# A change to a kernel

A Trainium2 kernel in raw Bass. Each change is traced through the code before it is run; then its result is given, and at the end why.

## The inputs

From the reference program:

~~~python
kernel_name = 'mk_conv_preact_d4_conv_nchw16_r4_534e66'
~~~

The reference program's inputs, by name, type and shape:

~~~text
x: float32 [8, 16, 32, 32]
L0_conv_W: float32 [4, 4, 48, 48, 3, 3]
L0_conv_b: float32 [4, 4, 48]
L1_conv_K: float32 [3, 3, 16, 16]
L3_conv_W: float32 [4, 4, 48, 48, 3, 3]
L3_conv_b: float32 [4, 4, 48]
~~~

## The kernel

This version passes the check below.

~~~python
from contextlib import ExitStack
import numpy as np
import concourse.bass as bass
from concourse import mybir
F32 = mybir.dt.float32
F16 = mybir.dt.float16
ALU = mybir.AluOpType
ACT = mybir.ActivationFunctionType
AX = mybir.AxisListType
COLS, ROWS = 4, 4
N_GRID = COLS * ROWS
C = 16
RIGHT, UP, DOWN = range(3)
IMAGES, SIDE = 8, 32
HALVES = 2
NI = IMAGES // HALVES
PAIRS = SIDE // 2
PITCH = SIDE + 2
STORED = PAIRS + 1
PIX = PAIRS * SIDE
Q = 2 * C
TAPS = 6
W_SCALE = 256.0
GN_EPS = 1e-05
BANKS = 8
T_RING = 4
W_RING = 6
RAW_RING = 3
ACT_COPIES = {1: 2, 2: 1, 3: 1}
NOT_PACKED = ((1, 0), (1, 1), (3, 1), (3, 2), (3, 3))
COPIED_COLS = (0, COLS - 1)
ORDER = sorted(((c, r) for c in range(COLS) for r in range(ROWS)), key=lambda cr: (2 * cr[0] + cr[1], cr[0]))
def streams_in(c, r):
    if c == 0:
        return [DOWN]
    return [RIGHT] + [UP] * (r < ROWS - 1) + [DOWN] * (r > 0)
def streams_out(c, r):
    if c == COLS - 1:
        return [RIGHT] if r == ROWS - 1 else [DOWN]
    return [RIGHT] + [UP] * (r > 0) + [DOWN] * (r < ROWS - 1)
def copied(c, r):
    return [DOWN] if c in COPIED_COLS and DOWN in streams_out(c, r) else []
def target(c, r, stream):
    return {RIGHT: (c + 1, r), UP: (c + 1, r - 1), DOWN: (c, r + 1)}[stream]
ONE, TWO, TWO_PACKED, THREE, THREE_PACKED = range(5)
def scheme(c, r):
    plain = (c, r) in NOT_PACKED
    return {1: ONE, 2: TWO if plain else TWO_PACKED, 3: THREE if plain else THREE_PACKED}[len(streams_in(c, r))]
def places(c, r, stream):
    ins = streams_in(c, r)
    i = ins.index(stream)
    if len(ins) == 1:
        return [(0, 0, 0), (1, 1, 0), (0, 2, 0)]
    if len(ins) == 2:
        return [(0, i, 0), (1, 2 + i, 0)]
    return [(0, i, 0), (1, i, 1)]
def products(how):
    def taps(rows, plane, first):
        return [(rows, plane, tap % 2, tap // 2, first + tap) for tap in range(TAPS)]
    if how == ONE:
        return taps(3 * Q, 0, 0)
    if how == TWO:
        return taps(4 * Q, 0, 0) + taps(2 * Q, 0, TAPS)
    if how == TWO_PACKED:
        return taps(4 * Q, 0, 0) + [(4 * Q, 1, 0, dx, TAPS + dx) for dx in range(3)]
    if how == THREE:
        return taps(3 * Q, 0, 0) + taps(3 * Q, 1, 0) + taps(3 * Q, 0, TAPS)
    return taps(4 * Q, 0, 0) + [(3 * Q, 2, off, 0, 2 * TAPS + off) for off in range(2)] + taps(4 * Q, 1, TAPS)
WEIGHTS = {
    ONE: (3 * Q, TAPS, [(slice(2 * Q, 3 * Q), slice(0, TAPS), slice(0, TAPS))]),
    TWO: (4 * Q, TAPS, [(slice(0, 2 * Q), slice(0, TAPS), slice(TAPS, 2 * TAPS))]),
    TWO_PACKED: (4 * Q, TAPS, [(slice(2 * Q * off, 2 * Q * off + 2 * Q), slice(off, TAPS, 2), slice(TAPS, TAPS + 3))
                               for off in range(2)]),
    THREE: (3 * Q, TAPS, [(slice(0, 3 * Q), slice(0, TAPS), slice(TAPS, 2 * TAPS))]),
    THREE_PACKED: (4 * Q, 2 * TAPS + 2, [(slice(3 * Q, 4 * Q), slice(0, 2 * TAPS), slice(0, 2 * TAPS)),
                                         (slice(0, 3 * Q), slice(2 * TAPS, 2 * TAPS + 2), slice(2 * TAPS, 2 * TAPS + 2))]),
}
BLOCKS = 2 * TAPS + 2
TILES = {1: 4, 2: 2, 3: 1}
PACK_BANK = 0
PACK_FAR = 4
PACK_EARLY = 2
CONV = (-1, -1)
SETS = [("L0", c, r) for c, r in ORDER] + [("L1",) + CONV] + [("L3", c, r) for c, r in ORDER]
def set_shape(s):
    if s[0] == "L1":
        return 1, 1
    return len(streams_in(*s[1:])), len(streams_out(*s[1:]))
def scheme_of(s):
    return ONE if s[0] == "L1" else scheme(*s[1:])
def banks_of(n_out):
    return NI // TILES[n_out]
BOTH = None
def program_order():
    first, second = ([("cell", i, b) for i in range(n, n + N_GRID) for b in range(HALVES)] for n in (0, N_GRID + 1))
    return ([("norm", 0, BOTH)] + first + [("norm", 1, BOTH)] + [("conv", N_GRID, b) for b in range(HALVES)] +
            [("norm", 2, BOTH), ("gates", 2, BOTH), ("norm", 3, BOTH)] + second)
def jobs_of(st):
    return {"norm": 2, "gates": 1, "conv": 1}.get(st[0]) or banks_of(set_shape(SETS[st[1]])[1])
def build(nc, x, weights, biases, consts, out):
    with ExitStack() as ctx:
        def sb(name, shape, dt):
            return ctx.enter_context(nc.sbuf_tensor(name, shape, dt))
        def sem(name):
            return ctx.enter_context(nc.semaphore(name))
        res = sb("res", [128, HALVES, PIX], F32)
        inp = [[sb(f"inp{b}{r}", [128, NI, 2, STORED, PITCH], F16) for r in range(ROWS)] for b in range(HALVES)]
        cell_out = [[sb(f"cell_out{b}{k}", [128, NI, 2, STORED, PITCH], F16) for k in range(2)] for b in range(HALVES)]
        normed16 = [sb(f"normed16_{b}", [128, 2, STORED, PITCH], F16) for b in range(HALVES)]
        normed = sb("normed", [128, HALVES, PIX], F32)
        act_out = sb("act_out", [128, T_RING, PIX], F32)
        raw = sb("raw", [128, RAW_RING, BLOCKS * 3 * Q], F32)
        w16 = sb("w16", [128, W_RING, BLOCKS * 3 * Q], F16)
        shifts = {(b, r): sb(f"shifts{b}{r}", [3 * Q, NI, STORED, SIDE], F16) for b in range(HALVES) for r in range(1, ROWS - 1)}
        bias = sb("bias", [128, 2 * COLS * ROWS], F32)
        const = sb("const", [128, 257], F32)
        averager, partner, row_mask = const[:, 0:128], const[:, 128:256], const[:, 256:257]
        stat6 = sb("stat6", [128, HALVES, 6], F32)
        own = sb("own", [128, HALVES, 2], F32)
        mean, offset, share, var4, root, inverse, better, scale = (
            sb(name, [128, HALVES], F32) for name in
            ("mean", "offset", "share", "var4", "root", "inverse", "better", "scale"))
        rowsum = sb("rowsum", [128, HALVES, SIDE], F32)
        prod = sb("prod", [128, HALVES, PIX], F32)
        gate = sb("gate", [128, HALVES, PAIRS], F32)
        bank = [ctx.enter_context(nc.psum_tensor(f"bank{i}", [128, PIX], F32)) for i in range(BANKS)]
        x_loaded = [sem(f"x_loaded{b}") for b in range(HALVES)]
        consts_loaded = sem("consts_loaded")
        raw_loaded = [sem(f"raw_loaded{i}") for i in range(RAW_RING)]
        raw_scaled = sem("raw_scaled")
        raw_high = sem("raw_high")
        low_step = sem("low_step")
        weights_ready = sem("weights_ready")
        zeroed = sem("zeroed")
        sums_ready = sem("sums_ready")
        act_bank_read = sem("act_bank_read")
        dve_bank_read = sem("dve_bank_read")
        high_done = sem("high_done")
        cell_written = sem("cell_written")
        dve_step = sem("dve_step")
        stat_ready = sem("stat_ready")
        var_ready = sem("var_ready")
        root_ready = sem("root_ready")
        rowsum_ready = sem("rowsum_ready")
        high_split = sem("high_split")
        low_split = sem("low_split")
        dve_shifted = sem("dve_shifted")
        act_shifted = sem("act_shifted")
        dve_entered = sem("dve_entered")
        act_entered = sem("act_entered")
        stored = sem("stored")
        dve_shift_done = sem("dve_shift_done")
        act_shift_done = sem("act_shift_done")
        packed_early = sem("packed_early")
        packed = sem("packed")
        dve_moved = sem("dve_moved")
        act_moved = sem("act_moved")
        moved = {(b, r, s): sem(f"moved{b}_{r}_{s}") for b in range(HALVES) for r in range(ROWS) for s in range(3)}
        program = program_order()
        order = [(st, k) for st in program for k in range(jobs_of(st))]
        jobs = {st: [j for j, (o, _) in enumerate(order) if o == st] for st in program}
        emptied, counts = {}, {act_bank_read: 0, dve_bank_read: 0}
        for st in program:
            signal = act_bank_read if st[0] == "cell" else dve_bank_read
            for j in jobs[st]:
                counts[signal] += 1
                emptied[j] = (signal, counts[signal])
        norms = [st for st in program if st[0] == "norm"]
        feeds = {0: 0, 1: N_GRID, 3: N_GRID + 1}
        entries = [(i, b) for i in feeds.values() for b in range(HALVES)]
        halves = {b: [st for st in program if st[0] == "cell" and st[2] == b] for b in range(HALVES)}
        def moves(st):
            _, i, b = st
            _, c, r = SETS[i]
            outs = streams_out(c, r)
            tiles = TILES[len(outs)]
            source = cell_out[b][cell_no[st] % 2]
            each = NI // tiles
            found = []
            for s in sorted(outs, reverse=True):
                g = outs.index(s)
                tc, tr = target(c, r, s)
                if tc == COLS or s in copied(c, r):
                    continue
                together = len(streams_in(tc, tr)) == 3
                for part, quad, plane in places(tc, tr, s)[:1 if together else None]:
                    parts, planes = (slice(0, 2),) * 2 if together else (slice(part, part + 1), slice(plane, plane + 1))
                    for t in range(tiles):
                        for par in range(2):
                            p = 128 // tiles * t + Q * g + C * par
                            d = Q * quad + C * par
                            found.append((moved[b, tr, s], source[p:p + C, 0:each, parts, 0:PAIRS],
                                          inp[b][tr][d:d + C, t * each:t * each + each, planes, par:par + PAIRS]))
            return found
        def copies(st, engine):
            _, i, b = st
            _, c, r = SETS[i]
            outs = streams_out(c, r)
            tiles = TILES[len(outs)]
            each = NI // tiles
            source = cell_out[b][cell_no[st] % 2]
            found = []
            for s in copied(c, r):
                tc, tr = target(c, r, s)
                for n, (part, quad, plane) in enumerate(places(tc, tr, s)):
                    if (ACT_COPIES[len(streams_in(tc, tr))] == n) != (engine == "act"):
                        continue
                    for t in range(tiles):
                        p = 128 // tiles * t + Q * outs.index(s)
                        to = inp[b][tr][:, t * each:t * each + each, plane]
                        found.append(((to[Q * quad:Q * quad + Q, :, 1:STORED], source[p:p + Q, 0:each, part, 0:PAIRS]),
                                      (to[Q * quad:Q * quad + C], source[p:p + C, 0:each, part])))
            return found
        copiers = {"dve": (dve_shift_done, dve_moved), "act": (act_shift_done, act_moved)}
        cells = [st for st in program if st[0] == "cell"]
        cell_no = {st: n for b in range(HALVES) for n, st in enumerate(halves[b])}
        packing = [st for st in cells if scheme(*SETS[st[1]][1:]) in (TWO_PACKED, THREE_PACKED)]
        packed_at = {}
        for st in packing:
            n, (_, c, r) = program.index(st), SETS[st[1]]
            def newest(streams):
                sources = [{RIGHT: (c - 1, r), UP: (c - 1, r + 1), DOWN: (c, r - 1)}[s] for s in streams]
                return max(m for m, o in enumerate(program[:n])
                           if o[0] == "cell" and o[2] == st[2] and SETS[o[1]][1:] in sources)
            ins = streams_in(c, r)
            if len(ins) == 3:
                at = program[max(n - PACK_EARLY, newest(ins[:2]) + 2)]
                packed_at.setdefault((at, 0), []).append(("early", st))
                ins = ins[2:]
            near = newest(ins) > n - PACK_FAR
            at = program[n - (1 if near else 2)]
            soon = DOWN in ins and DOWN in copied(c, r - 1)
            packed_at.setdefault((at, 0 if soon else min(PACK_BANK, len(jobs[at]) - 1) + 1), []).append(("late", st))
        places_of = sorted(packed_at, key=lambda a: (program.index(a[0]), a[1]))
        late = [st for place in places_of for which, st in packed_at[place] if which == "late"]
        early = [st for place in places_of for which, st in packed_at[place] if which == "early"]
        pack_no = {st: n + 1 for n, st in enumerate(late)}
        early_no = {st: n + 1 for n, st in enumerate(early)}
        copying = [st for st in cells if copied(*SETS[st[1]][1:])]
        copy_no = {st: n + 1 for n, st in enumerate(copying)}
        totals = {}
        arrivals, left = {}, {}
        for st in cells:
            _, i, b = st
            _, c, r = SETS[i]
            if (c, r) != (0, 0):
                for s in streams_in(c, r):
                    arrivals[st, s] = []
                    if r and s in copied(c, r - 1) and s == DOWN:
                        above = next(o for o in halves[b] if SETS[o[1]] == (SETS[i][0], c, r - 1))
                        arrivals[st, s] += [(done, copy_no[above]) for _, done in copiers.values()]
                    else:
                        arrivals[st, s].append((moved[b, r, s], totals[b, r, s]))
            for s in streams_out(c, r):
                tc, tr = target(c, r, s)
                n = len([m for m in moves(st) if m[0] is moved[b, tr, s]]) if tc < COLS else 0
                if n:
                    totals[b, tr, s] = totals.get((b, tr, s), 0) + 16 * n
                    left.setdefault(st, []).append((moved[b, tr, s], totals[b, tr, s]))
            if st in copy_no:
                left.setdefault(st, []).extend((done, copy_no[st]) for _, done in copiers.values())
        def written(st):
            return emptied[jobs[st][-1]][1]
        block = ctx.enter_context(nc.Block())
        @block.sync
        def _(sp):
            def load_weights(i):
                rows, blocks, _ = WEIGHTS[scheme_of(SETS[i])]
                width = blocks * set_shape(SETS[i])[1] * Q
                if i >= RAW_RING:
                    sp.wait_ge(weights_ready, i - RAW_RING + 1)
                sp.dma_start(raw[0:rows, i % RAW_RING, 0:width], weights[i, 0:rows, 0:width]).then_inc(
                    raw_loaded[i % RAW_RING], 16)
            for b in range(HALVES):
                sp.dma_start(res[:, b, :], x[b]).then_inc(x_loaded[b], 16)
            sp.dma_start(const[:, :], consts).then_inc(consts_loaded, 16)
            sp.dma_start(bias[:, :], biases).then_inc(consts_loaded, 16)
            for i in range(RAW_RING):
                load_weights(i)
            ahead = RAW_RING
            for st in cells:
                sp.wait_ge(cell_written, written(st))
                for signal, source, to in moves(st):
                    sp.dma_start(to, source).then_inc(signal, 16)
                while st[2] == 0 and ahead < len(SETS) and ahead <= st[1] + RAW_RING:
                    load_weights(ahead)
                    ahead += 1
            for b in range(HALVES):
                sp.dma_start(out[b], res[:, b, :]).then_inc(stored, 16)
            sp.wait_ge(stored, 16 * HALVES)
        @block.gpsimd
        def _(pool):
            for b in range(HALVES):
                last = pool.memset(normed16[b][:, :, :, :], 0.0)
            last.then_inc(zeroed, 1)
            for b in range(HALVES):
                for r in range(ROWS):
                    pool.memset(inp[b][r][:, :, 0, 0:STORED:PAIRS, :], 0.0)
                    last = pool.memset(inp[b][r][:, :, 1, 0:STORED:PAIRS, :], 0.0)
            last.then_inc(zeroed, 1)
            for b in range(HALVES):
                for k in range(2):
                    for part in range(2):
                        pool.memset(cell_out[b][k][:, :, part, :, 0:PITCH:PITCH - 1], 0.0)
                        last = pool.memset(cell_out[b][k][:, :, part, PAIRS, 1:1 + SIDE], 0.0)
            last.then_inc(zeroed, 1)
            n_lows = 0
            for i, s in enumerate(SETS):
                rows, blocks, lows = WEIGHTS[scheme_of(s)]
                m = set_shape(s)[1] * Q
                width = blocks * m
                slot = i % W_RING
                f = raw[0:rows, i % RAW_RING, 0:width]
                pool.wait_ge(raw_loaded[i % RAW_RING], 16 * (i // RAW_RING + 1))
                if i >= W_RING:
                    kind = "conv" if SETS[i - W_RING][0] == "L1" else "cell"
                    pool.wait_ge(sums_ready, jobs[kind, i - W_RING, HALVES - 1][-1] + 1)
                if i:
                    pool.wait_ge(weights_ready, i)
                pool.tensor_scalar(f, f, W_SCALE, None, ALU.mult).then_inc(raw_scaled, 1)
                pool.wait_ge(raw_scaled, i + 1)
                pool.tensor_copy(w16[0:rows, slot, 0:width], f).then_inc(raw_high, 1)
                pool.wait_ge(raw_high, i + 1)
                f, w = (v.rearrange("p (k m) -> p k m", m=m) for v in (raw[:, i % RAW_RING, 0:blocks * m],
                                                                       w16[:, slot, 0:BLOCKS * m]))
                for n, (lanes, loaded, to) in enumerate(lows):
                    if n:
                        n_lows += 1
                        low.then_inc(low_step, 1)
                        pool.wait_ge(low_step, n_lows)
                    low = pool.tensor_tensor(w[lanes, to], f[lanes, loaded], w[lanes, loaded], ALU.subtract)
                low.then_inc(weights_ready, 1)
        @block.tensor
        def _(pe):
            def conv(st, k):
                _, i, b = st
                n_in, n_out = set_shape(SETS[i])
                m, tiles = n_out * Q, TILES[n_out]
                r = 0 if st[0] == "conv" else SETS[i][2]
                steps = products(scheme_of(SETS[i]))
                j = jobs[st][k]
                for n, (rows, plane, off, dx, block_no) in enumerate(steps):
                    if k == 0 and st in pack_no and plane == 1 and steps[n - 1][1] != 1:
                        pe.wait_ge(packed, pack_no[st])
                    for t in range(tiles):
                        p, image = 128 // tiles * t, t * len(jobs[st]) + k
                        source = shifts[b, r][0:rows, image] if plane == 2 else inp[b][r][0:rows, image, plane]
                        last = pe.matmul(bank[j % BANKS][p:p + m, :],
                                         w16[0:rows, i % W_RING, block_no * m:block_no * m + m],
                                         source[:, off:off + PAIRS, dx:dx + SIDE],
                                         start=n == 0, stop=n == len(steps) - 1)
                last.then_inc(sums_ready, 1)
            pe.wait_ge(consts_loaded, 32)
            for j, (st, k) in enumerate(order):
                kind, i, b = st
                if j >= BANKS:
                    pe.wait_ge(*emptied[j - BANKS])
                if kind == "norm":
                    pe.wait_ge(stat_ready, 2 * i + k + 1)
                    pe.matmul(bank[j % BANKS][:, 0:HALVES], averager, share[:, :] if k else own[:, :, 0],
                              start=True, stop=True).then_inc(sums_ready, 1)
                elif kind == "gates":
                    pe.wait_ge(rowsum_ready, 1)
                    pe.matmul(bank[j % BANKS][:, 0:HALVES * SIDE], partner, rowsum[:, :, :].rearrange("p b x -> p (b x)"),
                              start=True, stop=True).then_inc(sums_ready, 1)
                else:
                    if k == 0:
                        pe.wait_ge(zeroed, 2)
                        pe.wait_ge(weights_ready, i + 1)
                        if (i, b) not in entries:
                            for s in streams_in(*SETS[i][1:]):
                                for signal, count in arrivals[st, s]:
                                    pe.wait_ge(signal, count)
                            if st in early_no:
                                pe.wait_ge(packed_early, early_no[st])
                    if (i, b) in entries:
                        n = NI * entries.index((i, b)) + TILES[set_shape(SETS[i])[1]] * (k + 1)
                        pe.wait_ge(dve_entered, n)
                        pe.wait_ge(act_entered, n)
                    conv(st, k)
        def enter(eng, copy, i, b, shares, shifted, entered):
            n = entries.index((i, b))
            tiles = TILES[set_shape(SETS[i])[1]]
            images = [t * (NI // tiles) + k for k in range(NI // tiles) for t in range(tiles)]
            for j in images:
                for part, quad in shares:
                    last = copy(inp[b][0][Q * quad:Q * quad + Q, j, 0, 1:STORED, :],
                                normed16[b][Q * j:Q * j + Q, part, 0:PAIRS, :])
                last.then_inc(shifted, 1)
            for k, j in enumerate(images):
                eng.wait_ge(shifted, NI * n + k + 1)
                for part, quad in shares:
                    last = copy(inp[b][0][Q * quad:Q * quad + C, j, 0, :, :],
                                normed16[b][Q * j:Q * j + C, part, :, :])
                last.then_inc(entered, 1)
        def copy_streams(eng, copy, name, st):
            if st not in copy_no:
                return
            shift_done, done = copiers[name]
            todo = copies(st, name)
            eng.wait_ge(cell_written, written(st))
            for (to, source), _ in todo:
                last = copy(to, source)
            last.then_inc(shift_done, 1)
            eng.wait_ge(shift_done, copy_no[st])
            for _, (to, source) in todo:
                last = copy(to, source)
            last.then_inc(done, 1)
        @block.scalar
        def _(act):
            act.wait_ge(consts_loaded, 32)
            act.wait_ge(zeroed, 2)
            n = 0
            for st in program:
                kind, i, b = st
                if kind == "norm":
                    act.wait_ge(var_ready, i + 1)
                    act.activation(root[:, :], var4[:, :], ACT.Sqrt).then_inc(root_ready, 1)
                    if i in feeds:
                        for b in range(HALVES):
                            act.wait_ge(high_split, entries.index((feeds[i], b)) + 1)
                            enter(act, act.copy, feeds[i], b, [(0, 2)], act_shifted, act_entered)
                elif kind == "cell":
                    _, c, r = SETS[i]
                    p = 3 * Q if set_shape(SETS[i])[1] == 3 else 128
                    col = (0 if i < N_GRID else N_GRID) + c * ROWS + r
                    for j in jobs[st]:
                        act.wait_ge(sums_ready, j + 1)
                        if n >= T_RING:
                            act.wait_ge(cell_written, n - T_RING + 1)
                        act.activation(act_out[0:p, n % T_RING, :], bank[j % BANKS][0:p, :], ACT.Relu,
                                       bias=bias[0:p, col:col + 1], scale=1.0 / W_SCALE).then_inc(act_bank_read, 1)
                        n += 1
                    copy_streams(act, act.copy, "act", st)
        @block.vector
        def _(dve):
            done = [0]
            def step(ins):
                done[0] += 1
                ins.then_inc(dve_step, 1)
                dve.wait_ge(dve_step, done[0])
            def norm(st):
                n = st[1]
                mean_job, var_job = jobs[st]
                for b in range(HALVES):
                    if n == 0:
                        dve.wait_ge(x_loaded[b], 16)
                    last = dve.bn_stats(stat6[:, b, :], res[:, b, :])
                step(last)
                for b in range(HALVES):
                    last = dve.bn_aggr(own[:, b, :], stat6[:, b, :])
                last.then_inc(stat_ready, 1)
                dve.wait_ge(sums_ready, mean_job + 1)
                dve.tensor_copy(mean[:, :], bank[mean_job % BANKS][:, 0:HALVES])
                dve.tensor_tensor(offset[:, :], own[:, :, 0], bank[mean_job % BANKS][:, 0:HALVES],
                                  ALU.subtract).then_inc(dve_bank_read, 1)
                dve.wait_ge(dve_bank_read, emptied[mean_job][1])
                for b in range(HALVES):
                    last = dve.scalar_tensor_tensor(share[:, b:b + 1], offset[:, b:b + 1], offset[:, b:b + 1],
                                                    own[:, b, 1:2], ALU.mult, ALU.add)
                last.then_inc(stat_ready, 1)
                dve.wait_ge(sums_ready, var_job + 1)
                dve.tensor_scalar(var4[:, :], bank[var_job % BANKS][:, 0:HALVES], GN_EPS, 0.25,
                                  ALU.add, ALU.mult).then_inc(dve_bank_read, 1)
                dve.wait_ge(dve_bank_read, emptied[var_job][1])
                dve.sem_inc(var_ready, 1)
                dve.wait_ge(root_ready, n + 1)
                step(dve.reciprocal(inverse[:, :], root[:, :]))
                for b in range(HALVES):
                    last = dve.scalar_tensor_tensor(better[:, b:b + 1], var4[:, b:b + 1], inverse[:, b:b + 1],
                                                    root[:, b:b + 1], ALU.mult, ALU.add)
                step(last)
                step(dve.reciprocal(scale[:, :], better[:, :]))
                for b in range(HALVES):
                    ins = dve.tensor_scalar(normed[:, b, :], res[:, b, :], mean[:, b:b + 1], scale[:, b:b + 1],
                                            ALU.subtract, ALU.mult)
                    if n in feeds:
                        step(ins)
                        split(n, b)
                if n not in feeds:
                    step(ins)
            def split(n, b):
                e = entries.index((feeds[n], b)) + 1
                t = normed[:, b, :].rearrange("p (a x) -> p a x", a=PAIRS)
                high = normed16[b][:, 0, 0:PAIRS, 1:1 + SIDE]
                dve.wait_ge(zeroed, 2)
                dve.tensor_copy(high, t).then_inc(high_split, 1)
                dve.wait_ge(high_split, e)
                dve.tensor_tensor(normed16[b][:, 1, 0:PAIRS, 1:1 + SIDE], t, high, ALU.subtract).then_inc(low_split, 1)
                dve.wait_ge(low_split, e)
                enter(dve, dve.tensor_copy, feeds[n], b, [(0, 0), (1, 1)], dve_shifted, dve_entered)
            def conv_add(st):
                b, j = st[2], jobs[st][0]
                y = bank[j % BANKS][:, :].rearrange("p (a x) -> p a x", a=PAIRS)
                r = res[:, b, :].rearrange("p (a x) -> p a x", a=PAIRS)
                dve.wait_ge(sums_ready, j + 1)
                step(dve.scalar_tensor_tensor(r[:, 0:PAIRS - 1, 0:SIDE - 1], y[:, 0:PAIRS - 1, 0:SIDE - 1],
                                              1.0 / W_SCALE, r[:, 0:PAIRS - 1, 0:SIDE - 1], ALU.mult, ALU.add))
                dve.scalar_tensor_tensor(r[:, PAIRS - 1, 0:SIDE - 1], y[:, PAIRS - 1, 0:SIDE - 1], row_mask,
                                         r[:, PAIRS - 1, 0:SIDE - 1], ALU.mult, ALU.add).then_inc(dve_bank_read, 1)
                dve.wait_ge(dve_bank_read, emptied[j][1])
            def gates(st):
                j = jobs[st][0]
                t, pr = ([v[:, b, :].rearrange("p (a x) -> p a x", a=PAIRS) for b in range(HALVES)]
                         for v in (normed, prod))
                for b in range(HALVES):
                    last = dve.tensor_reduce(rowsum[:, b, :], t[b].rearrange("p a x -> p x a"), AX.X, ALU.add)
                last.then_inc(rowsum_ready, 1)
                dve.wait_ge(sums_ready, j + 1)
                for b in range(HALVES):
                    total = bank[j % BANKS][:, b * SIDE:b * SIDE + SIDE].unsqueeze(1).broadcast_to([128, PAIRS, SIDE])
                    last = dve.tensor_tensor(pr[b], t[b], total, ALU.mult)
                last.then_inc(dve_bank_read, 1)
                dve.wait_ge(dve_bank_read, emptied[j][1])
                for b in range(HALVES):
                    last = dve.tensor_reduce(gate[:, b, :], pr[b], AX.X, ALU.add)
                step(last)
                for b in range(HALVES):
                    dots = gate[:, b, :].unsqueeze(2).broadcast_to([128, PAIRS, SIDE])
                    last = dve.scalar_tensor_tensor(pr[b], dots, 0.0, t[b], ALU.is_gt, ALU.mult)
                step(last)
                for b in range(HALVES):
                    last = dve.tensor_tensor(res[:, b, :], res[:, b, :], prod[:, b, :], ALU.add)
                step(last)
            def pack(at, bank_no):
                for which, st in packed_at.get((at, bank_no), []):
                    _, i, b = st
                    r = SETS[i][2]
                    to = inp[b][r]
                    ins = streams_in(*SETS[i][1:])
                    waits = ins[:2] if which == "early" else ins[-1:] if len(ins) == 3 else ins
                    for s in waits:
                        for signal, count in arrivals[st, s]:
                            dve.wait_ge(signal, count)
                    if which == "early":
                        for dx in range(3):
                            dve.tensor_copy(shifts[b, r][Q * dx:Q * dx + Q], to[0:Q, :, 0, :, dx:dx + SIDE])
                        dve.tensor_copy(to[3 * Q:4 * Q, :, 0], to[Q:2 * Q, :, 0]).then_inc(packed_early, 1)
                    elif len(ins) == 3:
                        dve.tensor_copy(to[3 * Q:4 * Q, :, 1], to[2 * Q:3 * Q, :, 0]).then_inc(packed, 1)
                    else:
                        for off in range(2):
                            last = dve.tensor_copy(to[2 * Q * off:2 * Q * off + 2 * Q, :, 1, 0:PAIRS],
                                                   to[0:2 * Q, :, 0, off:off + PAIRS])
                        last.then_inc(packed, 1)
            def cell(st):
                _, i, b = st
                last_cell = SETS[i][1:] == (COLS - 1, ROWS - 1)
                p = 3 * Q if set_shape(SETS[i])[1] == 3 else 128
                n = cell_no[st]
                if n >= 2:
                    for signal, count in left.get(halves[b][n - 2], []):
                        dve.wait_ge(signal, count)
                if n < 2:
                    dve.wait_ge(zeroed, 3)
                for k, j in enumerate(jobs[st]):
                    pack(st, k)
                    m = emptied[j][1] - 1
                    t = act_out[0:p, m % T_RING, :]
                    dve.wait_ge(act_bank_read, m + 1)
                    if last_cell:
                        dve.tensor_tensor(res[:, b, :], res[:, b, :], t, ALU.add).then_inc(cell_written, 1)
                        dve.wait_ge(cell_written, m + 1)
                    else:
                        t = t.rearrange("p (a x) -> p a x", a=PAIRS)
                        high = cell_out[b][n % 2][0:p, k, 0, 0:PAIRS, 1:1 + SIDE]
                        low = cell_out[b][n % 2][0:p, k, 1, 0:PAIRS, 1:1 + SIDE]
                        dve.tensor_copy(high, t).then_inc(high_done, 1)
                        highs[0] += 1
                        dve.wait_ge(high_done, highs[0])
                        dve.tensor_tensor(low, t, high, ALU.subtract).then_inc(cell_written, 1)
                pack(st, len(jobs[st]))
                copy_streams(dve, dve.tensor_copy, "dve", st)
            highs = [0]
            for st in program:
                if st[0] == "norm":
                    norm(st)
                elif st[0] == "gates":
                    gates(st)
                elif st[0] == "conv":
                    conv_add(st)
                else:
                    cell(st)
    return nc
def to_lanes(x):
    v = x.reshape(HALVES, NI, C, PAIRS, 2, SIDE).transpose(0, 1, 4, 2, 3, 5)
    return np.ascontiguousarray(v.reshape(HALVES, 128, PIX))
def from_lanes(v):
    v = v.reshape(HALVES, NI, 2, C, PAIRS, SIDE).transpose(0, 1, 3, 4, 2, 5)
    return np.ascontiguousarray(v.reshape(IMAGES, C, SIDE, SIDE))
def weight_set(w, outs, how):
    n_in = w.shape[1] // C
    v = np.zeros((n_in, 2, C, 3, 2, len(outs), 2, C), w.dtype)
    for g, o in enumerate(outs):
        part = w[o * C:o * C + C].reshape(C, n_in, C, 3, 3)
        for off in range(2):
            for p_in in range(2):
                for p_out in range(2):
                    ky = 2 * off - p_in - p_out + 1
                    if 0 <= ky < 3:
                        v[:, p_in, :, :, off, g, p_out, :] = part[:, :, :, ky, :].transpose(1, 2, 3, 0)
    m = len(outs) * Q
    v = v.reshape(n_in * Q, TAPS * m)
    if how == THREE_PACKED:
        a = np.concatenate([v, v[Q:2 * Q]])
        b = np.concatenate([v, v[2 * Q:3 * Q]])
        shifts = v[0:Q].reshape(Q, 3, 2 * m).transpose(1, 0, 2).reshape(3 * Q, 2 * m)
        c = np.concatenate([shifts, np.zeros((Q, 2 * m), w.dtype)])
        return np.concatenate([a, b, c], axis=1)
    return np.concatenate([v] * {ONE: 3, TWO: 2, TWO_PACKED: 2, THREE: 1}[how])
def kernel(x, L0_conv_W, L0_conv_b, L1_conv_K, L3_conv_W, L3_conv_b):
    import concourse.bacc as bacc
    from concourse.bass_utils import run_bass_kernel_spmd
    x, k1 = np.asarray(x), np.asarray(L1_conv_K)
    grids = {"L0": (np.asarray(L0_conv_W), np.asarray(L0_conv_b)), "L3": (np.asarray(L3_conv_W), np.asarray(L3_conv_b))}
    weights = np.zeros((len(SETS), 128, BLOCKS * 3 * Q), np.float32)
    biases = np.zeros((128, 2 * N_GRID), np.float32)
    for i, (layer, c, r) in enumerate(SETS):
        n_in, n_out = set_shape(SETS[i])
        if layer == "L1":
            w = k1.reshape(C, 3, 3, C).transpose(3, 0, 1, 2)
            outs = [0]
        else:
            outs = streams_out(c, r)
            w = grids[layer][0][c, r][:, :n_in * C]
            lanes = np.stack([grids[layer][1][c, r].reshape(3, C)[o] for o in outs])
            lanes = np.repeat(lanes[:, None], 2, axis=1).reshape(-1)
            lanes = np.tile(lanes, TILES[n_out])
            biases[:len(lanes), (0 if layer == "L0" else N_GRID) + c * ROWS + r] = lanes
        v = weight_set(w, outs, scheme_of(SETS[i]))
        weights[i, :v.shape[0], :v.shape[1]] = v
    lane = np.arange(128)
    image, parity, channel = lane // Q, lane // C % 2, lane % C
    same_image = image[:, None] == image[None, :]
    same_group = same_image & (channel[:, None] // 2 == channel[None, :] // 2)
    partners = same_image & (channel[:, None] % 8 == channel[None, :] % 8) & (channel[:, None] != channel[None, :])
    consts = np.zeros((128, 257), np.float32)
    consts[:, 0:128] = np.where(same_group, 0.25, 0.0)
    consts[:, 128:256] = np.where(partners, 1.0, 0.0)
    consts[:, 256] = np.where(parity == 0, 1.0 / W_SCALE, 0.0)
    arrays = {"x_in": to_lanes(x), "weights_in": weights, "biases_in": biases, "consts_in": consts}
    nc = bacc.Bacc("TRN2", target_bir_lowering=False, num_devices=1)
    args = [nc.dram_tensor(n, a.shape, F32, kind="ExternalInput").ap() for n, a in arrays.items()]
    out = nc.dram_tensor("x_out", (HALVES, 128, PIX), F32, kind="ExternalOutput").ap()
    build(nc, *args, out)
    result = run_bass_kernel_spmd(nc, [arrays], core_ids=[0])
    return from_lanes(result.results[0]["x_out"])
~~~

## The check

Each version is built for the chip and then run in the instruction-level simulator with its race detector on. The run must end, and the outputs must be finite and agree with the reference within bounds. A version can fail by a data race, a semaphore race, a deadlock, NaN or inf, wrong values, a read of memory that it has not written, or a refusal by the build. The simulator fills memory that was never written with NaN and refuses most reads of bytes that still belong to an earlier tile.

## Change 1, to the kernel above

~~~diff
--- before.py
+++ after.py
@@ -90,6 +90,14 @@
     return ONE if s[0] == "L1" else scheme(*s[1:])
 def banks_of(n_out):
     return NI // TILES[n_out]
+BUSY_N = 256
+ACT_BEHIND = 1
+NORM_BUSY = (0, 0, 0, 0)
+CONV_BUSY = (0, 0)
+GATES_BUSY = 0
+ENTRY_BUSY = (0, 0)
+CELL_BUSY = {}
+SEQ_ENTRY = 0
 BOTH = None
 def program_order():
     first, second = ([("cell", i, b) for i in range(n, n + N_GRID) for b in range(HALVES)] for n in (0, N_GRID + 1))
@@ -108,6 +116,7 @@
         cell_out = [[sb(f"cell_out{b}{k}", [128, NI, 2, STORED, PITCH], F16) for k in range(2)] for b in range(HALVES)]
         normed16 = [sb(f"normed16_{b}", [128, 2, STORED, PITCH], F16) for b in range(HALVES)]
         normed = sb("normed", [128, HALVES, PIX], F32)
+        zeros = sb("zeros", [128, BUSY_N], F16)
         act_out = sb("act_out", [128, T_RING, PIX], F32)
         raw = sb("raw", [128, RAW_RING, BLOCKS * 3 * Q], F32)
         w16 = sb("w16", [128, W_RING, BLOCKS * 3 * Q], F16)
@@ -132,6 +141,7 @@
         low_step = sem("low_step")
         weights_ready = sem("weights_ready")
         zeroed = sem("zeroed")
+        zeros_ready = sem("zeros_ready")
         sums_ready = sem("sums_ready")
         act_bank_read = sem("act_bank_read")
         dve_bank_read = sem("dve_bank_read")
@@ -192,7 +202,7 @@
                             found.append((moved[b, tr, s], source[p:p + C, 0:each, parts, 0:PAIRS],
                                           inp[b][tr][d:d + C, t * each:t * each + each, planes, par:par + PAIRS]))
             return found
-        def copies(st, engine):
+        def copies(st, engine, k):
             _, i, b = st
             _, c, r = SETS[i]
             outs = streams_out(c, r)
@@ -207,9 +217,9 @@
                         continue
                     for t in range(tiles):
                         p = 128 // tiles * t + Q * outs.index(s)
-                        to = inp[b][tr][:, t * each:t * each + each, plane]
-                        found.append(((to[Q * quad:Q * quad + Q, :, 1:STORED], source[p:p + Q, 0:each, part, 0:PAIRS]),
-                                      (to[Q * quad:Q * quad + C], source[p:p + C, 0:each, part])))
+                        to = inp[b][tr][:, t * each + k, plane]
+                        found.append(((to[Q * quad:Q * quad + Q, 1:STORED], source[p:p + Q, k, part, 0:PAIRS]),
+                                      (to[Q * quad:Q * quad + C], source[p:p + C, k, part])))
             return found
         copiers = {"dve": (dve_shift_done, dve_moved), "act": (act_shift_done, act_moved)}
         cells = [st for st in program if st[0] == "cell"]
@@ -237,9 +247,9 @@
         pack_no = {st: n + 1 for n, st in enumerate(late)}
         early_no = {st: n + 1 for n, st in enumerate(early)}
         copying = [st for st in cells if copied(*SETS[st[1]][1:])]
-        copy_no = {st: n + 1 for n, st in enumerate(copying)}
+        copied_before = {st: sum(len(jobs[o]) for o in copying[:n]) for n, st in enumerate(copying)}
         totals = {}
-        arrivals, left = {}, {}
+        arrivals, left, copied_from = {}, {}, {}
         for st in cells:
             _, i, b = st
             _, c, r = SETS[i]
@@ -248,7 +258,8 @@
                     arrivals[st, s] = []
                     if r and s in copied(c, r - 1) and s == DOWN:
                         above = next(o for o in halves[b] if SETS[o[1]] == (SETS[i][0], c, r - 1))
-                        arrivals[st, s] += [(done, copy_no[above]) for _, done in copiers.values()]
+                        copied_from[st, s] = above
+                        arrivals[st, s] += [(done, copied_before[above] + len(jobs[above])) for _, done in copiers.values()]
                     else:
                         arrivals[st, s].append((moved[b, r, s], totals[b, r, s]))
             for s in streams_out(c, r):
@@ -257,8 +268,8 @@
                 if n:
                     totals[b, tr, s] = totals.get((b, tr, s), 0) + 16 * n
                     left.setdefault(st, []).append((moved[b, tr, s], totals[b, tr, s]))
-            if st in copy_no:
-                left.setdefault(st, []).extend((done, copy_no[st]) for _, done in copiers.values())
+            if st in copied_before:
+                left.setdefault(st, []).extend((done, copied_before[st] + len(jobs[st])) for _, done in copiers.values())
         def written(st):
             return emptied[jobs[st][-1]][1]
         block = ctx.enter_context(nc.Block())
@@ -290,6 +301,7 @@
             sp.wait_ge(stored, 16 * HALVES)
         @block.gpsimd
         def _(pool):
+            pool.memset(zeros[:, :], 0.0).then_inc(zeros_ready, 1)
             for b in range(HALVES):
                 last = pool.memset(normed16[b][:, :, :, :], 0.0)
             last.then_inc(zeroed, 1)
@@ -297,12 +309,6 @@
                 for r in range(ROWS):
                     pool.memset(inp[b][r][:, :, 0, 0:STORED:PAIRS, :], 0.0)
                     last = pool.memset(inp[b][r][:, :, 1, 0:STORED:PAIRS, :], 0.0)
-            last.then_inc(zeroed, 1)
-            for b in range(HALVES):
-                for k in range(2):
-                    for part in range(2):
-                        pool.memset(cell_out[b][k][:, :, part, :, 0:PITCH:PITCH - 1], 0.0)
-                        last = pool.memset(cell_out[b][k][:, :, part, PAIRS, 1:1 + SIDE], 0.0)
             last.then_inc(zeroed, 1)
             n_lows = 0
             for i, s in enumerate(SETS):
@@ -315,6 +321,8 @@
                 if i >= W_RING:
                     kind = "conv" if SETS[i - W_RING][0] == "L1" else "cell"
                     pool.wait_ge(sums_ready, jobs[kind, i - W_RING, HALVES - 1][-1] + 1)
+                if i == 1:
+                    pool.wait_ge(zeroed, 3)
                 if i:
                     pool.wait_ge(weights_ready, i)
                 pool.tensor_scalar(f, f, W_SCALE, None, ALU.mult).then_inc(raw_scaled, 1)
@@ -330,6 +338,14 @@
                         pool.wait_ge(low_step, n_lows)
                     low = pool.tensor_tensor(w[lanes, to], f[lanes, loaded], w[lanes, loaded], ALU.subtract)
                 low.then_inc(weights_ready, 1)
+                if i == 0:
+                    pool.wait_ge(weights_ready, 1)
+                    for b in range(HALVES):
+                        for k in range(2):
+                            for part in range(2):
+                                pool.memset(cell_out[b][k][:, :, part, :, 0:PITCH:PITCH - 1], 0.0)
+                                last = pool.memset(cell_out[b][k][:, :, part, PAIRS, 1:1 + SIDE], 0.0)
+                    last.then_inc(zeroed, 1)
         @block.tensor
         def _(pe):
             def conv(st, k):
@@ -350,11 +366,32 @@
                                          source[:, off:off + PAIRS, dx:dx + SIDE],
                                          start=n == 0, stop=n == len(steps) - 1)
                 last.then_inc(sums_ready, 1)
-            pe.wait_ge(consts_loaded, 32)
+            def still_missing(st, s, k):
+                if (st, s) not in copied_from:
+                    return 0
+                n = len(jobs[copied_from[st, s]])
+                images = range(k, NI, len(jobs[st]))
+                return n - 1 - max(image % n for image in images)
+            def keep_busy(j, n):
+                for _ in range(n):
+                    pe.matmul(bank[j % BANKS][:, 0:BUSY_N], zeros[:, 0:128], zeros[:, :], start=True, stop=True)
+            pe.wait_ge(zeros_ready, 1)
             for j, (st, k) in enumerate(order):
                 kind, i, b = st
                 if j >= BANKS:
                     pe.wait_ge(*emptied[j - BANKS])
+                if kind == "norm":
+                    keep_busy(j, NORM_BUSY[0 if i == 0 else 1 if k == 0 else 2])
+                elif kind == "gates":
+                    keep_busy(j, GATES_BUSY)
+                elif kind == "conv":
+                    keep_busy(j, CONV_BUSY[b])
+                elif k == 0 and (i, b) in entries:
+                    keep_busy(j, ENTRY_BUSY[b])
+                elif k == 0:
+                    keep_busy(j, CELL_BUSY.get((SETS[i][1], SETS[i][2], b), 0))
+                if j == 0:
+                    pe.wait_ge(consts_loaded, 32)
                 if kind == "norm":
                     pe.wait_ge(stat_ready, 2 * i + k + 1)
                     pe.matmul(bank[j % BANKS][:, 0:HALVES], averager, share[:, :] if k else own[:, :, 0],
@@ -367,10 +404,11 @@
                     if k == 0:
                         pe.wait_ge(zeroed, 2)
                         pe.wait_ge(weights_ready, i + 1)
-                        if (i, b) not in entries:
-                            for s in streams_in(*SETS[i][1:]):
-                                for signal, count in arrivals[st, s]:
-                                    pe.wait_ge(signal, count)
+                    if (i, b) not in entries:
+                        for s in streams_in(*SETS[i][1:]):
+                            for signal, count in arrivals[st, s] if k == 0 or (st, s) in copied_from else []:
+                                pe.wait_ge(signal, count - still_missing(st, s, k))
+                        if k == 0:
                             if st in early_no:
                                 pe.wait_ge(packed_early, early_no[st])
                     if (i, b) in entries:
@@ -382,27 +420,28 @@
             n = entries.index((i, b))
             tiles = TILES[set_shape(SETS[i])[1]]
             images = [t * (NI // tiles) + k for k in range(NI // tiles) for t in range(tiles)]
-            for j in images:
-                for part, quad in shares:
-                    last = copy(inp[b][0][Q * quad:Q * quad + Q, j, 0, 1:STORED, :],
-                                normed16[b][Q * j:Q * j + Q, part, 0:PAIRS, :])
-                last.then_inc(shifted, 1)
-            for k, j in enumerate(images):
-                eng.wait_ge(shifted, NI * n + k + 1)
-                for part, quad in shares:
-                    last = copy(inp[b][0][Q * quad:Q * quad + C, j, 0, :, :],
-                                normed16[b][Q * j:Q * j + C, part, :, :])
-                last.then_inc(entered, 1)
-        def copy_streams(eng, copy, name, st):
-            if st not in copy_no:
+            for k in range(0, NI, tiles):
+                for j in images[k:k + tiles]:
+                    for part, quad in shares:
+                        last = copy(inp[b][0][Q * quad:Q * quad + Q, j, 0, 1:STORED, :],
+                                    normed16[b][Q * j:Q * j + Q, part, 0:PAIRS, :])
+                last.then_inc(shifted, tiles)
+                eng.wait_ge(shifted, NI * n + k + tiles)
+                for j in images[k:k + tiles]:
+                    for part, quad in shares:
+                        last = copy(inp[b][0][Q * quad:Q * quad + C, j, 0, :, :],
+                                    normed16[b][Q * j:Q * j + C, part, :, :])
+                last.then_inc(entered, tiles)
+        def copy_streams(eng, copy, name, st, k):
+            if st not in copied_before:
                 return
             shift_done, done = copiers[name]
-            todo = copies(st, name)
-            eng.wait_ge(cell_written, written(st))
+            todo = copies(st, name, k)
+            eng.wait_ge(cell_written, emptied[jobs[st][k]][1])
             for (to, source), _ in todo:
                 last = copy(to, source)
             last.then_inc(shift_done, 1)
-            eng.wait_ge(shift_done, copy_no[st])
+            eng.wait_ge(shift_done, copied_before[st] + k + 1)
             for _, (to, source) in todo:
                 last = copy(to, source)
             last.then_inc(done, 1)
@@ -424,14 +463,17 @@
                     _, c, r = SETS[i]
                     p = 3 * Q if set_shape(SETS[i])[1] == 3 else 128
                     col = (0 if i < N_GRID else N_GRID) + c * ROWS + r
-                    for j in jobs[st]:
+                    for k, j in enumerate(jobs[st]):
                         act.wait_ge(sums_ready, j + 1)
                         if n >= T_RING:
                             act.wait_ge(cell_written, n - T_RING + 1)
                         act.activation(act_out[0:p, n % T_RING, :], bank[j % BANKS][0:p, :], ACT.Relu,
                                        bias=bias[0:p, col:col + 1], scale=1.0 / W_SCALE).then_inc(act_bank_read, 1)
                         n += 1
-                    copy_streams(act, act.copy, "act", st)
+                        if k >= ACT_BEHIND:
+                            copy_streams(act, act.copy, "act", st, k - ACT_BEHIND)
+                    for k in range(max(0, len(jobs[st]) - ACT_BEHIND), len(jobs[st])):
+                        copy_streams(act, act.copy, "act", st, k)
         @block.vector
         def _(dve):
             done = [0]
@@ -569,8 +611,8 @@
                         highs[0] += 1
                         dve.wait_ge(high_done, highs[0])
                         dve.tensor_tensor(low, t, high, ALU.subtract).then_inc(cell_written, 1)
+                    copy_streams(dve, dve.tensor_copy, "dve", st, k)
                 pack(st, len(jobs[st]))
-                copy_streams(dve, dve.tensor_copy, "dve", st)
             highs = [0]
             for st in program:
                 if st[0] == "norm":
~~~

### Trace

1. The hunks, in order.
- New constants: `BUSY_N`, `ACT_BEHIND = 1`, and `*_BUSY` tables that are all zero or empty.
- New SBUF tensor `zeros` [128, 256] fp16 and new semaphore `zeros_ready`.
- `copies(st, engine, k)` now covers one image slot `k` per tile.
- `copy_no` becomes `copied_before`, counting jobs. `arrivals` and `left` follow it, and `copied_from` is new.
- Pool: `zeros` memset first; the `cell_out` memsets move after weight set 0; a `zeroed` wait at `i == 1`.
- PE: `still_missing`, `keep_busy`, the `consts_loaded` wait moves to `j == 0`, and arrivals are waited for per job.
- `enter` works in groups of `tiles` images and increments by `tiles`. `copy_streams` takes `k`.
- ACT and DVE call `copy_streams` per job; on DVE the calls come before the final `pack`.

2. New operands and space. `keep_busy(j, n)` loops `range(n)`, and every n is 0: `NORM_BUSY`, `CONV_BUSY`, `GATES_BUSY` and `ENTRY_BUSY` hold zeros, and `CELL_BUSY.get(..., 0)` returns 0. No extra matmul is emitted, so no bank is touched. `zeros` is written by Pool only, and PE waits `zeros_ready` 1, which Pool's first instruction raises. SBUF grows by 512 bytes per partition. The larger terms are `inp` 73984, `cell_out` 36992, `shifts` 17408, `raw` 16128 and `w16` 16128. With the rest the total is about 187.9 thousand bytes, below the roughly 208 KiB the Trainium skill's SBUF page calls usable.

3. Moved `cell_out` memsets: could a border be read before it is written? `zeroed` reaches 1 (`normed16`), 2 (`inp`), and 3 after set 0. PE and ACT wait for 2, which no longer includes `cell_out` and did not need to. DVE does `if n < 2: dve.wait_ge(zeroed, 3)` before the first cell on each of the two buffers of each half. Border readers are the DMAs on SP and the copies on ACT and DVE. SP and ACT wait `cell_written`, whose increments come from DVE instructions issued after that wait, so the order is transitive. DVE's own copies also follow it.

4. Can Pool hang on the move? Set 0 waits `raw_loaded[0]` 16, which SP issues without waiting on Pool. Then come `raw_scaled` 1, `raw_high` 1 and `weights_ready` 1. The memsets then raise `zeroed` to 3, and set 1 waits for 3 after them. The scheme of set 0, cell (0,0), is ONE with a single low entry, so `low` carries only `weights_ready`. Apart from the `raw_loaded` waits, all of this is Pool waiting on earlier Pool work.

5. `copies` shapes and slots. `to = inp[b][tr][:, t * each + k, plane]` is [128, 17, 34]. `to[32 rows, 1:STORED]` is [32, 16, 34], and `source[p:p + Q, k, part, 0:PAIRS]` is [32, 16, 34]. The second copy is [16, 17, 34] on both sides. `each = NI // tiles` equals `len(jobs[st])`, so k runs over 0..each-1 and together the jobs cover every image. Start partitions are multiples of 32 on both sides.

6. Counts of the copies. Copying cells are (0,0) with 2 jobs, (0,1) and (0,2) with 4 each, and (3,0), (3,1), (3,2) with 1 each, per half. For (0,0) half 0, `copied_before` is 0; half 1 has 2; (0,1) half 0 has 4. Each `copy_streams` raises `shift_done` once and waits `copied_before + k + 1`: 1 and 2, then 3 and 4, then 5 onwards. Is `todo` ever empty, leaving `last` unset? For one input there are three places: ACT takes n = 2 and DVE takes 0 and 1. For two or three inputs there are two places: ACT takes 1 and DVE takes 0. Neither list is empty.

7. Does PE read an image before its copy? The wait is `count - still_missing`.
- (0,1) from (0,0): n = 2, images [k]. k = 0 needs 1 copy, k = 1 needs 2, k = 2 needs image 2, residue 0, hence 1, and k = 3 needs 2. Copy job 0 carries images 0 and 2, and job 1 carries 1 and 3.
- (0,2) from (0,1): n = 4, missing 3-k, so k+1 copies are required. That is exact.
- (0,3) from (0,2): two jobs, images k and k+2. Missing is 1-k, so k = 0 needs 3 copies, covering images 0 and 2, and k = 1 needs 4.
- Column 3: n = 1, missing 0, full count.

Both copier semaphores are in `arrivals`, each raised by one engine in its queue order. A lower threshold asked after a higher one is already met. The copies still running write other images than the matmul reads.

8. Does an early copy overwrite an input still being read? Column 0 cell (0,r) writes `inp[b][r+1]`. In L0 its only earlier writer is the memset, covered by `zeroed`; in L3 the norms and the conv separate it from the L0 readers. In column 3 each cell has one job: (2,r+1) has sort key 5+r against 6+r for (3,r). PE runs it first, and the Trainium skill's TensorE page says matmuls start and complete in program order. The sum that starts the copy chain therefore follows those reads.

9. Source side and `left`. `cell_out[b][n % 2]` is reused two cells later, after DVE waits `copied_before + len(jobs)` on both copiers. That is the last job's value. Each copy waits `emptied[jobs[st][k]][1]` on `cell_written`; for cells this is the cumulative number that job's DVE subtract raises, so slot k is complete.

10. `ACT_BEHIND`. With 4 jobs: after k = 1, 2, 3 ACT copies 0, 1, 2, and the tail loop does 3. With 2: 0 then 1. With 1: only the tail, `range(0, 1)`. Could ACT and DVE wait on each other? ACT waits for DVE's subtract of job k-1, which needs an activation already issued. DVE's later `left` wait needs ACT copies that depend on earlier DVE work. The packs inside DVE wait on `moved` DMAs: `copied` inputs occur only in column 0, where the scheme is ONE, and in (3,1) to (3,3), which are `NOT_PACKED`. SP's moves for older cells do not depend on the waiting pack. PE's extra waits look only at an earlier cell, so no cycle forms.

11. `enter` groups. For (0,0), tiles = 2 and images are [0, 2, 1, 3]: groups [0, 2] and [1, 3]. `shifted` goes 2, 4 within entry 0, and waits are `4n + k + 2` with k = 0, 2. For conv, tiles = 4 and one group waits 4n + 4. PE waits `NI * entry + TILES * (k + 1)`: 2, 4, then for half 1 6, 8. These agree. The shifted write of 32 lanes is followed by the 16-lane overwrite only after the wait. The last instruction's increment covers the others through the FIFO queues of ACT and DVE.

12. The increments are now 2 or 4 on compute instructions. The Trainium skill's overview says compute semaphores increment by 1, so this deserves caution. It does not say that a larger step is refused, and each of these semaphores has a single engine raising it with waits at exactly its steps, so no partial value matters. This remains a small risk of a build refusal that the printed lines do not settle.

13. The `consts_loaded` wait. PE waits 32 at `j == 0`, before the first averager matmul, and job 0 is a norm. The partner matrix is used later on the same queue. Nothing reads `const` earlier on PE.

14. Weighing. No ordering, shape or count fault emerged. The riskiest new access is PE reading `inp[b][r]` image by image while copies to other images run. It closes with `pe.wait_ge(signal, count - still_missing(st, s, k))`, exact for 2-to-4, 4-to-4 and 4-to-2 jobs. The increment by `tiles` is the residual doubt. The forecast is a pass.

Verdict before the run: it passes the check (chance of passing: 90 in 100).

### Result

The version passed the check.

## Why change 1 passed

A near version failed with a data race:

~~~text
RaceCondition: Serialization hazard (Pool instruction with Q7 core 0 writing SBUF partitions 64-79 then Pool instruction with Q7 core 4 writing SBUF partitions 64-79): the earlier instruction is Pool instruction #27 and engine Pool is only synchronized with Pool instructions through #26 when the current instruction issues; two Q7 cores both reading, or both writing, the same 16 SBUF partitions at the same time can corrupt data and hang the Pool engine (seen on trn2 hardware). Make the Pool engine wait for the earlier instruction's completion before it issues the current one.
Earlier instruction:
[cut]
~~~

From that version to this one:

~~~diff
--- before.py
+++ after.py
@@ -322,4 +322,6 @@
                     kind = "conv" if SETS[i - W_RING][0] == "L1" else "cell"
                     pool.wait_ge(sums_ready, jobs[kind, i - W_RING, HALVES - 1][-1] + 1)
+                if i == 1:
+                    pool.wait_ge(zeroed, 3)
                 if i:
                     pool.wait_ge(weights_ready, i)
@@ -338,4 +340,5 @@
                 low.then_inc(weights_ready, 1)
                 if i == 0:
+                    pool.wait_ge(weights_ready, 1)
                     for b in range(HALVES):
                         for k in range(2):
~~~

The easiest place to break was Pool. Change 1 moves the `cell_out` memsets behind weight set 0. That set ends with `low = pool.tensor_tensor(w[lanes, to], ...)`; for `ONE`, `lanes` is `slice(2 * Q, 3 * Q)`, partitions 64 to 95. Cores count from the operand's start, so core 0 writes 64-79. The next instruction, a memset on 128 partitions from 0, has core 4 writing 64-79. Program order does not hold the cores back from each other.

`pool.wait_ge(weights_ready, 1)` after `if i == 0:` makes Pool wait for the subtract. The near version lacks it, and its message describes this shape: core 0, then core 4, on 64-79, with Pool synchronized only through #26 when #27 is the earlier instruction. The pair is likely `low` and the first moved memset, as the quoted part names no lines.

The deciding rule is in the message: two Q7 cores must not both write the same 16 partitions unordered. The GPSIMD page says consecutive Pool instructions are no barrier between cores.

In the kernel before the change the memsets came first, and `if i: pool.wait_ge(weights_ready, i)` protected what followed each set's last subtract. The other added line, `pool.wait_ge(zeroed, 3)`, orders the memsets before set 1; removing it alone was not run.

The trace in hindsight. The forecast was right, but the deciding hazard was never examined. Step 4 asked only "Can Pool hang on the move?" and listed `weights_ready` 1 without asking which cores write partitions 64-79 in `low` and in the memset after it. Step 14 then put the main risk in PE's per-image reads, which steps 6 and 7 close correctly: copy totals 2, 4 and 4, thresholds recounted.

One statement in the trace is false, without effect on its conclusion: step 3 says that a `zeroed` count of 2 "no longer includes `cell_out`". Before the change, 2 also covered only `normed16` and `inp`, and the `cell_out` memsets raised it to 3.

The pass settles step 12's doubt for the build and simulator: increments of 2 and 4 were accepted. It settles nothing about them on a chip.

To carry over. When a Pool instruction is moved next to one whose operand starts at another partition, map each operand's cores from its own start and find a completion wait between the two.
